# A change to a kernel

A Trainium2 kernel in Tile. Each change is traced through the code before it is run; then its result is given, and at the end why.

## The inputs

From the reference program:

~~~python
kernel_name = 'mk_adj_seq_d2_adj_512_4fa527'
~~~

The reference program's inputs, by name, type and shape:

~~~text
x: float32 [2708, 512]
adj: int32 [2708, 2708]
L0_gnn_Wq: float32 [512, 512]
L0_gnn_bq: float32 [512]
L0_gnn_Wk: float32 [512, 512]
L0_gnn_bk: float32 [512]
L0_gnn_Wv: float32 [512, 512]
L0_gnn_bv: float32 [512]
L0_gnn_Wo: float32 [512, 512]
L0_gnn_bo: float32 [512]
L0_gnn_W1: float32 [2048, 512]
L0_gnn_b1: float32 [2048]
L0_gnn_W2: float32 [512, 2048]
L0_gnn_b2: float32 [512]
L0_gnn_ln1_g: float32 [512]
L0_gnn_ln1_b: float32 [512]
L0_gnn_ln2_g: float32 [512]
L0_gnn_ln2_b: float32 [512]
L1_gnn_Wq: float32 [512, 512]
L1_gnn_bq: float32 [512]
L1_gnn_Wk: float32 [512, 512]
L1_gnn_bk: float32 [512]
L1_gnn_Wv: float32 [512, 512]
L1_gnn_bv: float32 [512]
L1_gnn_Wo: float32 [512, 512]
L1_gnn_bo: float32 [512]
L1_gnn_W1: float32 [2048, 512]
L1_gnn_b1: float32 [2048]
L1_gnn_W2: float32 [512, 2048]
L1_gnn_b2: float32 [512]
L1_gnn_ln1_g: float32 [512]
L1_gnn_ln1_b: float32 [512]
L1_gnn_ln2_g: float32 [512]
L1_gnn_ln2_b: float32 [512]
~~~

## The kernel

This version passes the check below. Parts that the changes do not touch are left out, as marked.

~~~python
from contextlib import ExitStack
import concourse.bass as bass
import concourse.tile as tile
from concourse import mybir
from concourse.masks import make_identity
from concourse._compat import with_exitstack
F32 = mybir.dt.float32
I32 = mybir.dt.int32
U16 = mybir.dt.uint16
BF16 = mybir.dt.bfloat16
AF = mybir.ActivationFunctionType
ALU = mybir.AluOpType
AX = mybir.AxisListType
PSUM = bass.MemoryType.PSUM
DRAM = bass.MemoryType.DRAM
P = 128
DM = 512
NH = 8
DK = DM // NH
FF = 2048
NC = DM // P
NP = NH // 2
NFC = FF // P
TB = 512
KB = 512
EPS = 1e-5
NEG = -1.0e9
LOWEST = -3.0e38
SAFE = 60.0
LIST = 24
SEG = 247
CAPS = (22, 14, 13, 12, 12, 11, 11, 10, 10, 9, 9, 9, 9, 8, 8, 8, 7, 7, 7, 6, 5, 3)
# ... lines 33 to 42 stand in the diff
    N = x.shape[0]
    NT = (N + P - 1) // P
    NKB = (N + KB - 1) // KB
    blocks = [(b, min(TB, N - b)) for b in range(0, N, TB)]
    const = ctx.enter_context(tc.tile_pool(name="const", bufs=1))
    big = ctx.enter_context(tc.tile_pool(name="big", bufs=1))
    dram = ctx.enter_context(tc.tile_pool(name="dram", bufs=1, space=DRAM))
    ident = const.tile([P, P], F32, name="ident")
    make_identity(nc, ident)
    mhalf = const.tile([P, 1], F32, name="mhalf")
    nc.gpsimd.memset(mhalf, -0.5)
    qT_d = dram.tile([DM, N], F32, name="qT_d")
    cT_d = dram.tile([DM, N], F32, name="cT_d")
    x1_d = dram.tile([N, DM], F32, name="x1_d")
    x1T_d = dram.tile([DM, N], F32, name="x1T_d")
    def chunked(ap):
        return ap.rearrange("(c p) n -> p c n", p=P)
    def spread(pool, vec, name):
        t = pool.tile([P, DM], F32, name=name)
        nc.sync.dma_start(out=t, in_=vec.to_broadcast([P, DM]))
        return t
    def project(w, srcT):
        kT = big.tile([P, NP, N], F32, tag="kT", name="kT")
        v = big.tile([P, NT, DM], F32, tag="v", name="v")
        with tc.tile_pool(name="pw", bufs=1) as pw, tc.tile_pool(
            name="px", bufs=3
        ) as px, tc.tile_pool(name="pp", bufs=4, space=PSUM) as pp:
            xs = {}
            def load(i):
                b, bw = blocks[i]
                xs[i] = px.tile([P, NC, TB], F32, tag="xg", name="xg")
                nc.sync.dma_start(out=xs[i][:, :, :bw], in_=chunked(srcT)[:, :, b : b + bw])
# ... lines 75 to 79 left out
            bk = pw.tile([P, NC], F32, name="bk")
            nc.sync.dma_start(out=bk, in_=w["bk"])
            bq = pw.tile([P, NC], F32, name="bq")
# ... lines 83 to 89 left out
                    ps = pp.tile([P, TB], F32, tag="ps", name="ps")
# ... lines 91 to 101 left out
                qs = px.tile([P, NC, TB], F32, tag="qs", name="qs", bufs=2)
                for m in range(NC):
                    ps = pp.tile([P, TB], F32, tag="ps", name="ps")
# ... lines 105 to 118 left out
                    ps = pp.tile([P, TB], F32, tag="ps", name="ps")
# ... lines 120 to 129 left out
    def attend(kT, v):
        with tc.tile_pool(name="aq", bufs=2) as aq, tc.tile_pool(
            name="am", bufs=2
        ) as am, tc.tile_pool(name="asc", bufs=4) as asc, tc.tile_pool(
            name="apt", bufs=6
        ) as apt, tc.tile_pool(name="asm", bufs=4) as asm, tc.tile_pool(
            name="ps_s", bufs=2, space=PSUM
        ) as ps_s, tc.tile_pool(name="ps_t", bufs=2, space=PSUM) as ps_t, tc.tile_pool(
# ... lines 138 to 144 left out
                aj = am.tile([P, N], I32, tag="aj", name="aj", bufs=1)
# ... lines 146 to 148 left out
                dg = asm.tile([P, P], F32, tag="dg", name="dg", bufs=1)
# ... lines 150 to 163 left out
                    ps = ps_s.tile([P, 2, KB], F32, tag="ps", name="ps")
# ... lines 165 to 252 left out
            def finish(t, j, s, rb, ct):
                weigh(t, j, s, rb, ct)
                if j == NP - 1:
                    q0, r = t * P, min(P, N - t * P)
                    nc.gpsimd.dma_start(out=chunked(cT_d)[:, :, q0 : q0 + r], in_=ct[:, :, :r])
# ... lines 258 to 269 left out
    def feed_forward(w, src, dst, dstT):
        w1 = big.tile([P, NC, FF], F32, tag="kT", name="w1")
        w2 = big.tile([P, NFC, DM], F32, tag="v", name="w2")
        with tc.tile_pool(name="fw", bufs=1) as fw, tc.tile_pool(
            name="fx", bufs=2
        ) as fx, tc.tile_pool(name="fh", bufs=NFC) as fh, tc.tile_pool(
            name="fs", bufs=4
        ) as fs, tc.tile_pool(name="ps_o", bufs=2, space=PSUM) as ps_o, tc.tile_pool(
            name="ps_t", bufs=2, space=PSUM
        ) as ps_t, tc.tile_pool(name="ps_f", bufs=3, space=PSUM) as ps_f:
# ... lines 280 to 287 left out
            def load(i):
                b, bw = blocks[i]
                cg = fx.tile([P, NC, TB], F32, tag="cg", name="cg")
                nc.sync.dma_start(out=cg[:, :, :bw], in_=chunked(cT_d)[:, :, b : b + bw])
                xs = []
                for t0 in range(0, bw, P):
                    r = min(P, bw - t0)
                    xt = fs.tile([P, DM], F32, tag="xt", name="xt", bufs=6)
                    nc.sync.dma_start(out=xt[:r], in_=src[b + t0 : b + t0 + r, :])
                    nc.gpsimd.tensor_tensor(xt[:r], xt[:r], bo[:r], ALU.add)
                    xs.append(xt)
                inputs[i] = (cg, xs)
# ... lines 300 to 397 left out
            hs = after_attention(0)
            hT = turn(0, hs)
            for i in range(len(blocks)):
# ... lines 401 to 405 left out
                if more:
                    hT = turn(i + 1, hs_next)
                finish(i, hs, fts)
                if more:
                    hs = hs_next
    for n, w in enumerate(layers):
        last = n == len(layers) - 1
        kT, v = project(w, xT if n == 0 else x1T_d)
        attend(kT, v)
        feed_forward(w, x if n == 0 else x1_d, out if last else x1_d, None if last else x1T_d)
@with_exitstack
def by_edges(ctx: ExitStack, tc: tile.TileContext, x, xT, adj, layers, out, good):
    nc = tc.nc
    N = x.shape[0]
    NT = (N + P - 1) // P
    LW = N - (NT - 1) * P
    NL = len(layers)
    assert len(CAPS) == NT and max(CAPS) < LIST
    by_hand = (mybir.EngineType.PE, mybir.EngineType.Activation, mybir.EngineType.SP)
    ctx.enter_context(tc.manual_schedule(engines=set(by_hand)))
    const = ctx.enter_context(tc.tile_pool(name="const", bufs=1))
    dram = ctx.enter_context(tc.tile_pool(name="dram", bufs=1, space=DRAM))
# ... lines 428 to 436 stand in the diff
    nc.gpsimd.memset(ones, 1.0)
    mhalf = const.tile([P, 1], F32, name="mhalf")
    nc.gpsimd.memset(mhalf, -0.5)
    idx = const.tile([P, NT, LIST], I32, name="idx")
    minus = const.tile([P, NT, LIST], F32, name="minus")
    ident_i = const.tile([P, NT], I32, name="ident_i")
    flags = const.tile([P, 4 + NL], F32, name="flags")
    nc.vector.memset(flags, 1.0)
    kv_d = [dram.tile([N, 2 * DM], F32, name=f"kv_d{n}") for n in range(NL)]
    q_d = [dram.tile([N, DM], F32, name=f"q_d{n}") for n in range(NL)]
    q_own = dram.tile([N, DM], F32, name="q_own")
    zT_d = [None] + [dram.tile([NT, P, NC, P], F32, name=f"zT_d{n}") for n in range(1, NL)]
    xb_d = [None] + [dram.tile([N, DM], F32, name=f"xb_d{n}") for n in range(1, NL)]
    rec_d = dram.tile([N, 32], F32, name="rec_d")
    def chunked(ap):
        return ap.rearrange("(c p) n -> p c n", p=P)
    def matrix(w, name, tag):
        src = chunked(w[name])
        t = wts.tile([P, src.shape[1], src.shape[2]], F32, tag=tag, name=tag)
        k = max(1, src.shape[1] // 4)
        for c in range(0, src.shape[1], k):
            nc.sync.dma_start(out=t[:, c : c + k, :], in_=src[:, c : c + k, :])
        return t
    def row(w, name, tag=None):
        t = rows.tile([P, DM], F32, tag=tag or name, name=name)
        nc.sync.dma_start(out=t, in_=w[name].to_broadcast([P, DM]))
        return t
    def given_column(w, name):
        t = small.tile([P, NC], F32, tag=name, name=name, bufs=1)
        nc.sync.dma_start(out=t, in_=w[name])
# ... lines 467 to 739 stand in the diff
        nc.sync.dma_start(out=q_own[g * P : g * P + r, :], in_=xr[:r])
    def checked():
        longer = small.tile([P, NT], F32, tag="longer", name="longer", bufs=1)
        for g in range(NT):
            nc.gpsimd.tensor_copy(longer[:, g : g + 1], minus[:, g, CAPS[g] : CAPS[g] + 1])
        most = small.tile([P, 1], F32, tag="most", name="most", bufs=1)
        nc.vector.tensor_reduce(most, longer, AX.X, ALU.max)
        nc.vector.tensor_scalar(flags[:, 1:2], most, 0.0, None, ALU.is_lt)
        least = small.tile([P, 2], F32, tag="least", name="least", bufs=1)
        nc.vector.memset(least, 0.0)
        nc.vector.tensor_reduce(least[:, 0:1], minus[:, : NT - 1, 0], AX.X, ALU.min)
        nc.vector.tensor_copy(least[:LW, 1:2], minus[:LW, NT - 1, 0:1])
        nc.vector.tensor_scalar(flags[:, 2:4], least, 0.0, None, ALU.is_equal)
    def fetch(n, to, table, g):
        r = size(g)
        if n == 0:
            gather(to[:r], table, ident_i[:r, g : g + 1])
        else:
            nc.sync.dma_start(out=to[:r], in_=table[g * P : g * P + r, :])
    def gather(to, table, s):
        nc.gpsimd.indirect_dma_start(
            out=to,
            out_offset=None,
            in_=table[:, :],
            in_offset=bass.IndirectOffsetOnAxis(ap=s, axis=0),
            bounds_check=N - 1,
            oob_is_err=False,
        )
    def asked(n, g):
        r = size(g)
        q = at.tile([P, DM], F32, tag="q", name="q", bufs=2)
        if n == 0 and g not in blocks[0] + blocks[1]:
            gather(q[:r], q_d[0], ident_i[:r, g : g + 1])
        else:
# ... lines 774 to 780 stand in the diff
        chunks = [(a, b - a) for a, b in zip(cuts, cuts[1:])]
        sc = at.tile([P, LIST, NH], F32, tag="sc", name="sc", bufs=2)
        p = at.tile([P, LIST, NH], F32, tag="p", name="p", bufs=2)
        acc = at.tile([P, SLOTS, DM], F32, tag="acc", name="acc", bufs=2)
        def load(s0, c):
            kv = at.tile([P, SLOTS, 2 * DM], F32, tag="kv", name="kv", bufs=KVB)
            for s in range(s0, s0 + c):
                gather(kv[:r, s - s0, :], kv_d[n], idx[:r, g, s : s + 1])
            return kv
        def weights(kv, s0, c):
            nc.vector.tensor_tensor(
                kv[:r, :c, :DM],
                kv[:r, :c, :DM],
                q[:r].unsqueeze(1).to_broadcast([r, c, DM]),
                ALU.mult,
            )
            nc.vector.tensor_reduce(
                sc[:r, s0 : s0 + c, :],
                kv[:r, :c, :DM].rearrange("p s (h d) -> p s h d", d=DK),
                AX.X,
                ALU.add,
            )
        def weigh(kv, s0, c):
# ... lines 804 to 808 left out
            for i in range(1, c):
                for h in range(NH):
                    hd = slice(h * DK, (h + 1) * DK)
                    nc.scalar.activation(
# ... lines 813 to 815 left out
                        scale=p[:r, s0 + i, h : h + 1],
# ... lines 817 to 828 left out
        before = None
# ... lines 830 to 859 left out
        got[g] = cx
# ... lines 861 to 885 left out
    class Layer:
        def __init__(self, n, w):
            self.n, self.w, self.w1, self.w2 = n, w, [], []
        def load_first(self):
            w = self.w
            self.wo = matrix(w, "Wo", "wo")
            self.bv = column(w, "bv")
            if self.n == 0:
                self.bo = row(w, "bo")
            self.g1 = row(w, "ln1_g")
            self.nb2 = column(w, "b2")
            nc.vector.tensor_scalar(self.nb2, self.nb2, -1.0, None, ALU.mult)
            self.b1 = small.tile([P, NFC], F32, tag="b1", name="b1", bufs=1)
            nc.sync.dma_start(out=self.b1, in_=w["b1"])
        def load_w1(self, j):
            t = wts.tile([P, NC, 2 * P], F32, tag=f"w1_{j}", name="w1")
            nc.sync.dma_start(
                out=t, in_=chunked(self.w["W1"])[:, :, 2 * P * j : 2 * P * (j + 1)]
            )
            self.w1.append(t)
        def load_w2(self, j):
            t = wts.tile([P, 2, DM], F32, tag=f"w2_{j}", name="w2")
            nc.sync.dma_start(out=t, in_=chunked(self.w["W2"])[:, 2 * j : 2 * j + 2, :])
            self.w2.append(t)
        def load_second(self, temp):
            w = self.w
            def sum_of(one, tag, other):
                t, u = row(w, one, tag), temp()
                nc.sync.dma_start(out=u, in_=other.to_broadcast([P, DM]))
                nc.vector.tensor_tensor(t, t, u, ALU.add)
                return t
            self.e1b2 = sum_of("ln1_b", "e1b2", w["b2"])
            self.g2 = row(w, "ln2_g")
            if self.n == NL - 1:
                self.e2 = row(w, "ln2_b", "e2")
            else:
                self.e2 = sum_of("ln2_b", "e2", layers[self.n + 1]["bo"])
# ... lines 923 to 929 left out
        def queries(self, block, pool=None):
            n = self.n
            if pool is not None:
                both = at.tile([P, SLOTS, 2 * DM], F32, tag="kv", name="zTs", bufs=KVB)
# ... lines 934 to 939 left out
                    zT = dn.tile([P, NC, P], F32, tag="zT", name="zT", bufs=1)
# ... lines 941 to 947 left out
        def query(self, g, zT):
            n, r = self.n, size(g)
            q = project(lambda c: zT[:, c, :r], r, self.wq, "q")
            qs = dn.tile([P, DM], F32, tag="row", name="qs", bufs=3)
            nc.vector.scalar_tensor_tensor(
                qs[:r], q[:r], DK**-0.5, self.bq[:r], ALU.mult, ALU.add
            )
            nc.sync.dma_start(out=q_d[n][g * P : g * P + r, :], in_=qs[:r])
        def attended(self, block, got):
            hs = []
            for g in block:
                r = size(g)
                cx = got.pop(g)
                xb = dn.tile([P, DM], F32, tag="row", name="xb", bufs=3)
                fetch(self.n, xb, x if self.n == 0 else xb_d[self.n], g)
                cT = dn.tile([P, NC, P], F32, tag="cT", name="cT", bufs=2)
                flip(cx, r, cT[:, :, :r], self.bv)
                o = project(lambda c: cT[:, c, :r], r, self.wo, "o")
                h = dn.tile([P, DM], F32, tag="h", name="h", bufs=4)
                nc.vector.tensor_tensor(h[:r], o[:r], xb[:r], ALU.add)
                if self.n == 0:
                    nc.vector.tensor_tensor(h[:r], h[:r], self.bo[:r], ALU.add)
                norm(h, r, self.g1, self.e1b2)
                hs.append(h)
            return hs
# ... lines 973 to 980 left out
        def feed_forward(self, block, hs, hT):
# ... lines 982 to 1015 left out
            for g, a, h in zip(block, accs, hs):
# ... lines 1017 to 1020 left out
                if self.n == NL - 1:
                    nc.gpsimd.indirect_dma_start(
                        out=out,
                        out_offset=bass.IndirectOffsetOnAxis(ap=ident_i[:r, g : g + 1], axis=0),
                        in_=z[:r],
                        in_offset=None,
                        bounds_check=N - 1,
                        oob_is_err=False,
                    )
                zs.append(z)
            yield zs
        def keys_values(self, block, zs):
            n = self.n + 1
            kvs = at.tile([P, SLOTS, 2 * DM], F32, tag="kv", name="kvs", bufs=KVB)
            for i, (g, z) in enumerate(zip(block, zs)):
                r = size(g)
                zT = dn.tile([P, NC, P], F32, tag="cT", name="zT", bufs=2)
                if r < P:
                    nc.gpsimd.memset(zT, 0.0)
                flip(z, r, zT[:, :, :r], self.nbo)
                kv = kvs[:, i, :]
                k = project(lambda c: zT[:, c, :r], r, self.kv[0], "k")
                nc.vector.tensor_tensor(kv[:r, :DM], k[:r], self.bk[:r], ALU.add)
                v = project(lambda c: zT[:, c, :r], r, self.kv[1], "v")
                nc.scalar.copy(kv[:r, DM:], v[:r])
                nc.gpsimd.indirect_dma_start(
                    out=kv_d[n][:, :],
                    out_offset=bass.IndirectOffsetOnAxis(ap=ident_i[:r, g : g + 1], axis=0),
                    in_=kv[:r],
                    in_offset=None,
                    bounds_check=N - 1,
                    oob_is_err=False,
# ... lines 1053 to 1098 stand in the diff
            more = k + 1 < NB
            asking = iter(())
# ... lines 1101 to 1107 stand in the diff
                if f in (0, 3, 6, 9):
                    next(asking, None)
# ... lines 1110 to 1117 stand in the diff
                    nxt.load_w1(f // 2)
                    if f > 2:
                        nxt.load_w2(f // 2 - 1)
                if f == 5 and behind:
                    now.keys_values(*behind)
# ... lines 1123 to 1154 stand in the diff
    nc.tensor.matmul(pr[:1, :1], ones[:, :1], held, start=True, stop=True)
    nc.vector.tensor_copy(good, pr[:1, :1])
def gnn_transformer(tc: tile.TileContext, x, xT, adj, layers, out):
    nc = tc.nc
    with tc.tile_pool(name="result", bufs=1) as result:
        good = result.tile([1, 1], F32, name="good")
        by_edges(tc, x, xT, adj, layers, out, good)
        redo = result.tile([1, 1], I32, name="redo")
        nc.vector.tensor_scalar(redo, good, P - 0.5, None, ALU.is_lt)
        again = nc.values_load(redo[0:1, 0:1], min_val=0, max_val=1)
        with tc.If(again > 0):
            by_rows(tc, x, xT, adj, layers, out)
_MATRICES = ("Wq", "Wk", "Wv", "Wo", "W1", "W2")
_COLUMNS = ("bq", "bk", "b1")
_ROWS = ("bv", "bo", "b2", "ln1_g", "ln1_b", "ln2_g", "ln2_b")
def kernel(**inputs):
# ... lines 1171 to 1173 left out
    from concourse import mybir as _mybir
    from concourse.bass_utils import run_bass_kernel_spmd as _run
# ... lines 1176 to 1180 left out
        return nc.dram_tensor(name, a.shape, _mybir.dt.from_np(a.dtype), kind="ExternalInput").ap()
    x = _np.asarray(inputs["x"])
    xa, xTa = given("in_x", x), given("in_xT", x.T)
    adj = given("in_adj", _np.asarray(inputs["adj"]))
# ... lines 1185 to 1199 left out
~~~

## The check

Each version is built for the chip and then run in the instruction-level simulator with its race detector on. The run must end, and the outputs must be finite and agree with the reference within bounds. A version can fail by a data race, a semaphore race, a deadlock, NaN or inf, wrong values, a read of memory that it has not written, or a refusal by the build. The simulator fills memory that was never written with NaN and refuses most reads of bytes that still belong to an earlier tile. Tile gives a tile its slot at its first write; tiles of one tag take their slots in the order in which the code first writes them, while other ready work may be reordered; a deadlock over slots is found when the kernel is built.

## Change 1, to the kernel above

~~~diff
--- before.py
+++ after.py
@@ -33,10 +33,12 @@
 SLOTS = 2
 KVB = 5
 CXB = 3
-AHEAD = 4
-LEAD = 1.5
-RANKED = 15
-OWN = 18
+AHEAD = 7
+XB, XBS = 256, 11
+LEAD = 1.3
+RANKED = 18
+QT = 6
+OWN = 6
 @with_exitstack
 def by_rows(ctx: ExitStack, tc: tile.TileContext, x, xT, adj, layers, out):
     nc = tc.nc
@@ -428,9 +430,11 @@
     wts = ctx.enter_context(tc.tile_pool(name="wts", bufs=1))
     rows = ctx.enter_context(tc.tile_pool(name="rows", bufs=1))
     small = ctx.enter_context(tc.tile_pool(name="small", bufs=4))
+    dn = ctx.enter_context(tc.tile_pool(name="dn", bufs=2))
     ps_a = ctx.enter_context(tc.tile_pool(name="ps_a", bufs=1, space=PSUM))
     ps_f = ctx.enter_context(tc.tile_pool(name="ps_f", bufs=2, space=PSUM))
     ps = ctx.enter_context(tc.tile_pool(name="ps", bufs=4, space=PSUM))
+    at = None
     ident = const.tile([P, P], F32, name="ident")
     make_identity(nc, ident)
     ones = const.tile([P, P], F32, name="ones")
@@ -467,273 +471,287 @@
         return t
     def turned_row(col, name, scale):
         t = rows.tile([P, DM], F32, tag=name, name=name)
+        dg = dn.tile([P, NC, P], F32, tag="row", name="dg", bufs=3)
+        for c in range(NC):
+            nc.vector.tensor_scalar(
+                dg[:, c, :], ident, col[:, c : c + 1], scale, ALU.mult, ALU.mult
+            )
+        yield t
         pr = ps.tile([P, DM], F32, tag="g", name="pr")
         for c in range(NC):
-            dg = small.tile([P, P], F32, tag="dg", name="dg", bufs=1)
-            nc.vector.tensor_scalar(dg, ident, col[:, c : c + 1], scale, ALU.mult, ALU.mult)
-            nc.tensor.matmul(pr[:, c * P : (c + 1) * P], ones, dg, start=True, stop=True)
+            nc.tensor.matmul(pr[:, c * P : (c + 1) * P], ones, dg[:, c, :], start=True, stop=True)
         nc.vector.tensor_copy(t, pr)
-        return t
     def project(xs, r, wm, name):
         o = ps.tile([P, DM], F32, tag="g", name=name)
         for c in range(NC):
             nc.tensor.matmul(o[:r], xs(c), wm[:, c, :], start=(c == 0), stop=(c == NC - 1))
         return o
+    def finish(steps):
+        for _ in steps:
+            pass
     def column(w, name):
         t = small.tile([P, NC], F32, tag=name, name=name, bufs=1)
         nc.sync.dma_start(out=t, in_=w[name].rearrange("o (c p) -> p (o c)", p=P))
         return t
     def size(g):
         return min(P, N - g * P)
-    def first(w, meanwhile):
-        with tc.tile_pool(name="pa", bufs=2) as pa:
-            codes = [pa.tile([P, N], F32, tag=f"code{i}", name="code", bufs=1) for i in range(2)]
-            def halves(code, kind, i):
-                return code.bitcast(kind).rearrange("p (n two) -> p n two", two=2)[:, :, i]
-            for code in codes:
-                nc.gpsimd.iota(
-                    halves(code, U16, 0),
-                    [[1, N]],
-                    base=1,
-                    channel_multiplier=0,
-                    allow_small_or_imprecise_dtypes=True,
-                )
-            diag = pa.tile([P, P], I32, tag="diag", name="diag", bufs=1)
-            nc.gpsimd.tensor_copy(diag, ident)
-            parts = [(m, min(SEG, N - m)) for m in range(0, N, SEG)]
-            eighth = pa.tile([P, NT, len(parts)], F32, tag="eighth", name="eighth", bufs=1)
-            nc.gpsimd.memset(eighth[:, NT - 1, :], 0.0)
-            top = pa.tile([P, NT, LIST], F32, tag="top", name="top", bufs=1)
-            nc.gpsimd.memset(top[:, NT - 1, :], 0.0)
-            rec = pa.tile([P, NT, 32], F32, tag="rec", name="rec", bufs=1)
-            nc.gpsimd.memset(rec, 0.0)
+    def lists_of(pa):
+        codes = [pa.tile([P, N], F32, tag=f"code{i}", name="code", bufs=1) for i in range(2)]
+        def halves(code, kind, i):
+            return code.bitcast(kind).rearrange("p (n two) -> p n two", two=2)[:, :, i]
+        for code in codes:
             nc.gpsimd.iota(
-                rec[:, :, LIST : LIST + 1],
-                [[P, NT], [1, 1]],
-                base=0,
-                channel_multiplier=1,
-                allow_small_or_imprecise_dtypes=True,
-            )
-            by = pa.tile([P, LIST], F32, tag="by", name="by", bufs=1)
-            nc.gpsimd.iota(
-                by,
-                [[-1, LIST]],
-                base=LIST,
+                halves(code, U16, 0),
+                [[1, N]],
+                base=1,
                 channel_multiplier=0,
                 allow_small_or_imprecise_dtypes=True,
             )
-            tri = pa.tile([P, P], F32, tag="tri", name="tri", bufs=1)
-            nc.gpsimd.affine_select(
-                tri,
-                ones,
-                [[1, P]],
-                ALU.is_gt,
-                0.0,
-                base=0,
-                channel_multiplier=-1,
-            )
-            new = pa.tile([P, NT, 32], F32, tag="new", name="new", bufs=1)
-            nc.gpsimd.memset(new, 0.0)
-            nc.gpsimd.dma_start(
-                out=rec_d[: (NT - 1) * P, :].rearrange("(g p) c -> p g c", p=P),
-                in_=new[:, : NT - 1, :],
-            )
-            nc.gpsimd.dma_start(out=rec_d[(NT - 1) * P :, :], in_=new[:LW, NT - 1, :])
-            def lists(t):
-                q0, r = t * P, size(t)
-                aj = pa.tile([P, N], I32, tag="aj", name="aj")
-                nc.sync.dma_start(out=aj[:r], in_=adj[q0 : q0 + r, :])
-                nc.gpsimd.tensor_tensor(
-                    aj[:r, q0 : q0 + r], aj[:r, q0 : q0 + r], diag[:r, :r], ALU.add
+        diag = pa.tile([P, P], I32, tag="diag", name="diag", bufs=1)
+        nc.gpsimd.tensor_copy(diag, ident)
+        parts = [(m, min(SEG, N - m)) for m in range(0, N, SEG)]
+        eighth = pa.tile([P, NT, len(parts)], F32, tag="eighth", name="eighth", bufs=1)
+        nc.gpsimd.memset(eighth[:, NT - 1, :], 0.0)
+        top = pa.tile([P, NT, LIST], F32, tag="top", name="top", bufs=1)
+        nc.gpsimd.memset(top[:, NT - 1, :], 0.0)
+        rec = pa.tile([P, NT, 32], F32, tag="rec", name="rec", bufs=1)
+        nc.gpsimd.memset(rec, 0.0)
+        nc.gpsimd.iota(
+            rec[:, :, LIST : LIST + 1],
+            [[P, NT], [1, 1]],
+            base=0,
+            channel_multiplier=1,
+            allow_small_or_imprecise_dtypes=True,
+        )
+        by = pa.tile([P, LIST], F32, tag="by", name="by", bufs=1)
+        nc.gpsimd.iota(
+            by,
+            [[-1, LIST]],
+            base=LIST,
+            channel_multiplier=0,
+            allow_small_or_imprecise_dtypes=True,
+        )
+        tri = pa.tile([P, P], F32, tag="tri", name="tri", bufs=1)
+        nc.gpsimd.affine_select(
+            tri,
+            ones,
+            [[1, P]],
+            ALU.is_gt,
+            0.0,
+            base=0,
+            channel_multiplier=-1,
+        )
+        new = pa.tile([P, NT, 32], F32, tag="new", name="new", bufs=1)
+        nc.gpsimd.memset(new, 0.0)
+        nc.gpsimd.dma_start(
+            out=rec_d[: (NT - 1) * P, :].rearrange("(g p) c -> p g c", p=P),
+            in_=new[:, : NT - 1, :],
+        )
+        nc.gpsimd.dma_start(out=rec_d[(NT - 1) * P :, :], in_=new[:LW, NT - 1, :])
+        def lists(t):
+            q0, r = t * P, size(t)
+            aj = pa.tile([P, N], I32, tag="aj", name="aj")
+            nc.sync.dma_start(out=aj[:r], in_=adj[q0 : q0 + r, :])
+            nc.gpsimd.tensor_tensor(
+                aj[:r, q0 : q0 + r], aj[:r, q0 : q0 + r], diag[:r, :r], ALU.add
+            )
+            code = codes[t % 2]
+            nc.scalar.activation(halves(code, BF16, 1)[:r], aj[:r], AF.Square)
+            tops = pa.tile([P, len(parts), 8], F32, tag="tops", name="tops")
+            for k, (m, mw) in enumerate(parts):
+                nc.vector.max(out=tops[:r, k, :], in_=code[:r, m : m + mw])
+            nc.gpsimd.tensor_copy(eighth[:r, t, :], tops[:r, :, 7])
+            left = tops.rearrange("p k e -> p (k e)")
+            for k in range(0, LIST, 8):
+                nc.vector.max(out=top[:r, t, k : k + 8], in_=left[:r])
+                if k + 8 < LIST:
+                    cb = pa.tile([P, len(parts) * 8], F32, tag="cb", name="cb")
+                    nc.vector.match_replace(
+                        out=cb[:r],
+                        in_to_replace=top[:r, t, k : k + 8],
+                        in_values=left[:r],
+                        imm_value=0.0,
+                    )
+                    left = cb
+        def ranked():
+            big = lambda name: pa.tile([P, NT, LIST], F32, tag=name, name=name, bufs=1)
+            has = big("has")
+            nc.vector.tensor_scalar(has, top, 0.5, None, ALU.is_gt)
+            low = top.bitcast(U16).rearrange("p t (e two) -> p t e two", two=2)[:, :, :, 0]
+            count = pa.tile([P, NT], F32, tag="count", name="count", bufs=1)
+            nc.vector.tensor_reduce(count, has, AX.X, ALU.add)
+            hot = big("hot")
+            nc.vector.tensor_tensor(
+                hot,
+                count.unsqueeze(2).to_broadcast([P, NT, LIST]),
+                by.unsqueeze(1).to_broadcast([P, NT, LIST]),
+                ALU.is_equal,
+            )
+            before = big("before")
+            half = NT // 2
+            halved = lambda big: big.rearrange("p (h t) e -> p h t e", h=2)
+            b2, h2 = halved(before), halved(hot)
+            nc.vector.memset(b2[:, :, 0, :], 0.0)
+            for t in range(1, half):
+                nc.vector.tensor_tensor(
+                    b2[:, :, t, :], b2[:, :, t - 1, :], h2[:, :, t - 1, :], ALU.add
                 )
-                code = codes[t % 2]
-                nc.scalar.activation(halves(code, BF16, 1)[:r], aj[:r], AF.Square)
-                tops = pa.tile([P, len(parts), 8], F32, tag="tops", name="tops")
-                for k, (m, mw) in enumerate(parts):
-                    nc.vector.max(out=tops[:r, k, :], in_=code[:r, m : m + mw])
-                nc.gpsimd.tensor_copy(eighth[:r, t, :], tops[:r, :, 7])
-                left = tops.rearrange("p k e -> p (k e)")
-                for k in range(0, LIST, 8):
-                    nc.vector.max(out=top[:r, t, k : k + 8], in_=left[:r])
-                    if k + 8 < LIST:
-                        cb = pa.tile([P, len(parts) * 8], F32, tag="cb", name="cb")
-                        nc.vector.match_replace(
-                            out=cb[:r],
-                            in_to_replace=top[:r, t, k : k + 8],
-                            in_values=left[:r],
-                            imm_value=0.0,
-                        )
-                        left = cb
-            def ranked():
-                big = lambda name: pa.tile([P, NT, LIST], F32, tag=name, name=name, bufs=1)
-                has = big("has")
-                nc.vector.tensor_scalar(has, top, 0.5, None, ALU.is_gt)
-                low = top.bitcast(U16).rearrange("p t (e two) -> p t e two", two=2)[:, :, :, 0]
-                count = pa.tile([P, NT], F32, tag="count", name="count", bufs=1)
-                nc.vector.tensor_reduce(count, has, AX.X, ALU.add)
-                hot = big("hot")
+            a2 = pa.tile([P, 2, LIST], F32, tag="sum0", name="sum0", bufs=1)
+            nc.vector.tensor_tensor(a2, b2[:, :, half - 1, :], h2[:, :, half - 1, :], ALU.add)
+            nc.vector.tensor_tensor(
+                b2[:, 1, :, :],
+                b2[:, 1, :, :],
+                a2[:, 0, :].unsqueeze(1).to_broadcast([P, half, LIST]),
+                ALU.add,
+            )
+            a = pa.tile([P, LIST], F32, tag="sum1", name="sum1", bufs=1)
+            nc.vector.tensor_tensor(a, a2[:, 0, :], a2[:, 1, :], ALU.add)
+            run = pa.tile([P, LIST], F32, tag="run0", name="run0", bufs=1)
+            nc.vector.memset(run[:, 0:1], 0.0)
+            nc.vector.tensor_copy(run[:, 1:], a[:, : LIST - 1])
+            step, k = 1, 1
+            while step < LIST:
+                nxt = pa.tile([P, LIST], F32, tag=f"run{k}", name=f"run{k}", bufs=1)
+                nc.vector.tensor_copy(nxt[:, :step], run[:, :step])
                 nc.vector.tensor_tensor(
-                    hot,
-                    count.unsqueeze(2).to_broadcast([P, NT, LIST]),
-                    by.unsqueeze(1).to_broadcast([P, NT, LIST]),
-                    ALU.is_equal,
+                    nxt[:, step:], run[:, step:], run[:, : LIST - step], ALU.add
                 )
-                before = big("before")
-                half = NT // 2
-                halved = lambda big: big.rearrange("p (h t) e -> p h t e", h=2)
-                b2, h2 = halved(before), halved(hot)
-                nc.vector.memset(b2[:, :, 0, :], 0.0)
-                for t in range(1, half):
-                    nc.vector.tensor_tensor(
-                        b2[:, :, t, :], b2[:, :, t - 1, :], h2[:, :, t - 1, :], ALU.add
+                run, step, k = nxt, 2 * step, k + 1
+            nc.vector.tensor_tensor(
+                before, before, run.unsqueeze(1).to_broadcast([P, NT, LIST]), ALU.add
+            )
+            at = pa.tile([P, NT], F32, tag="at", name="at", bufs=1)
+            for h in range(2):
+                ts = slice(h * half, (h + 1) * half)
+                pr = ps.tile([P, DM], F32, tag="g", name="pr")
+                w = half * LIST
+                nc.tensor.matmul(
+                    pr[:, :w],
+                    tri,
+                    hot[:, ts, :].rearrange("p t e -> p (t e)"),
+                    start=True,
+                    stop=False,
+                )
+                nc.tensor.matmul(
+                    pr[:, :w],
+                    ones,
+                    before[:, ts, :].rearrange("p t e -> p (t e)"),
+                    start=False,
+                    stop=True,
+                )
+                nc.vector.tensor_tensor(
+                    hot[:, ts, :].rearrange("p t e -> p (t e)"),
+                    hot[:, ts, :].rearrange("p t e -> p (t e)"),
+                    pr[:, :w],
+                    ALU.mult,
+                )
+                nc.vector.tensor_reduce(at[:, ts], hot[:, ts, :], AX.X, ALU.add)
+            ranks = pa.tile([P, NT], I32, tag="ranks", name="ranks", bufs=1)
+            nc.vector.tensor_copy(ranks, at)
+            nc.vector.tensor_tensor(rec[:, :, :LIST], has, low, ALU.mult)
+            moved = []
+            for t in range(NT):
+                r = size(t)
+                move = nc.gpsimd.indirect_dma_start(
+                    out=rec_d[:, :],
+                    out_offset=bass.IndirectOffsetOnAxis(ap=ranks[:r, t : t + 1], axis=0),
+                    in_=rec[:r, t, :],
+                    in_offset=None,
+                    bounds_check=N - 1,
+                    oob_is_err=False,
+                )
+                tc.declare_no_dep(move.ins, group="moved", reason="no two tokens have one rank")
+                tc.add_to_no_dep_group("moved", move.ins)
+                moved.append(move)
+            back = nc.sync.dma_start(
+                out=new[:, : NT - 1, :],
+                in_=rec_d[: (NT - 1) * P, :].rearrange("(g p) c -> p g c", p=P),
+            )
+            rest = nc.sync.dma_start(out=new[:LW, NT - 1, :], in_=rec_d[(NT - 1) * P :, :])
+            for load in (back, rest):
+                for move in moved:
+                    tc.add_manual_dep(
+                        load.ins,
+                        move.ins.name,
+                        mybir.DependencyInfo(
+                            mybir.DependencyClass.Sync, mybir.DependencyReason.DATA
+                        ),
+                        reason="every list is in its place",
                     )
-                a2 = pa.tile([P, 2, LIST], F32, tag="sum0", name="sum0", bufs=1)
-                nc.vector.tensor_tensor(a2, b2[:, :, half - 1, :], h2[:, :, half - 1, :], ALU.add)
-                nc.vector.tensor_tensor(
-                    b2[:, 1, :, :],
-                    b2[:, 1, :, :],
-                    a2[:, 0, :].unsqueeze(1).to_broadcast([P, half, LIST]),
-                    ALU.add,
-                )
-                a = pa.tile([P, LIST], F32, tag="sum1", name="sum1", bufs=1)
-                nc.vector.tensor_tensor(a, a2[:, 0, :], a2[:, 1, :], ALU.add)
-                run = pa.tile([P, LIST], F32, tag="run0", name="run0", bufs=1)
-                nc.vector.memset(run[:, 0:1], 0.0)
-                nc.vector.tensor_copy(run[:, 1:], a[:, : LIST - 1])
-                step, k = 1, 1
-                while step < LIST:
-                    nxt = pa.tile([P, LIST], F32, tag=f"run{k}", name=f"run{k}", bufs=1)
-                    nc.vector.tensor_copy(nxt[:, :step], run[:, :step])
-                    nc.vector.tensor_tensor(
-                        nxt[:, step:], run[:, step:], run[:, : LIST - step], ALU.add
-                    )
-                    run, step, k = nxt, 2 * step, k + 1
-                nc.vector.tensor_tensor(
-                    before, before, run.unsqueeze(1).to_broadcast([P, NT, LIST]), ALU.add
-                )
-                at = pa.tile([P, NT], F32, tag="at", name="at", bufs=1)
-                for h in range(2):
-                    ts = slice(h * half, (h + 1) * half)
-                    pr = ps.tile([P, DM], F32, tag="g", name="pr")
-                    w = half * LIST
-                    nc.tensor.matmul(
-                        pr[:, :w],
-                        tri,
-                        hot[:, ts, :].rearrange("p t e -> p (t e)"),
-                        start=True,
-                        stop=False,
-                    )
-                    nc.tensor.matmul(
-                        pr[:, :w],
-                        ones,
-                        before[:, ts, :].rearrange("p t e -> p (t e)"),
-                        start=False,
-                        stop=True,
-                    )
-                    nc.vector.tensor_tensor(
-                        hot[:, ts, :].rearrange("p t e -> p (t e)"),
-                        hot[:, ts, :].rearrange("p t e -> p (t e)"),
-                        pr[:, :w],
-                        ALU.mult,
-                    )
-                    nc.vector.tensor_reduce(at[:, ts], hot[:, ts, :], AX.X, ALU.add)
-                ranks = pa.tile([P, NT], I32, tag="ranks", name="ranks", bufs=1)
-                nc.vector.tensor_copy(ranks, at)
-                nc.vector.tensor_tensor(rec[:, :, :LIST], has, low, ALU.mult)
-                moved = []
-                for t in range(NT):
-                    r = size(t)
-                    move = nc.gpsimd.indirect_dma_start(
-                        out=rec_d[:, :],
-                        out_offset=bass.IndirectOffsetOnAxis(ap=ranks[:r, t : t + 1], axis=0),
-                        in_=rec[:r, t, :],
-                        in_offset=None,
-                        bounds_check=N - 1,
-                        oob_is_err=False,
-                    )
-                    tc.declare_no_dep(move.ins, group="moved", reason="no two tokens have one rank")
-                    tc.add_to_no_dep_group("moved", move.ins)
-                    moved.append(move)
-                back = nc.sync.dma_start(
-                    out=new[:, : NT - 1, :],
-                    in_=rec_d[: (NT - 1) * P, :].rearrange("(g p) c -> p g c", p=P),
-                )
-                rest = nc.sync.dma_start(out=new[:LW, NT - 1, :], in_=rec_d[(NT - 1) * P :, :])
-                for load in (back, rest):
-                    for move in moved:
-                        tc.add_manual_dep(
-                            load.ins,
-                            move.ins.name,
-                            mybir.DependencyInfo(
-                                mybir.DependencyClass.Sync, mybir.DependencyReason.DATA
-                            ),
-                            reason="every list is in its place",
-                        )
-                nc.vector.tensor_copy(ident_i, new[:, :, LIST])
-                nc.vector.tensor_scalar(
-                    idx, new[:, :, :LIST], 1.0, 1.0, ALU.max, ALU.subtract
-                )
-                nc.vector.tensor_scalar(
-                    minus, new[:, :, :LIST], 0.0, NEG, ALU.is_equal, ALU.mult
-                )
-                most = pa.tile([P, 1], F32, tag="most", name="most", bufs=1)
-                nc.vector.tensor_reduce(most, eighth, AX.XY, ALU.max)
-                nc.vector.tensor_scalar(flags[:, 0:1], most, 0.5, None, ALU.is_le)
-            xg = {}
-            def load(i):
-                b, bw = i * TB, min(TB, N - i * TB)
-                xg[i] = pa.tile([P, NC, TB], F32, tag="xg", name="xg")
-                nc.sync.dma_start(out=xg[i][:, :, :bw], in_=chunked(xT)[:, :, b : b + bw])
-            def tokens(t):
-                i, c0 = t * P // TB, t * P % TB
-                return lambda c: xg[i][:, c, c0 : c0 + size(t)]
-            cols = given_column(w, "bq"), given_column(w, "bk")
-            load(0)
-            wk = matrix(w, "Wk", "wk")
-            bq = turned_row(cols[0], "bq", DK**-0.5)
-            bk = turned_row(cols[1], "bk", 1.0)
-            wv = matrix(w, "Wv", "wv")
-            lists(0)
-            wq = matrix(w, "Wq", "wq")
-            done, made = 1, []
-            def written():
-                t, kv, qs = made.pop(0)
-                r = size(t)
-                nc.scalar.dma_start(out=kv_d[0][t * P : t * P + r, :], in_=kv[:r])
-                nc.scalar.dma_start(out=q_d[0][t * P : t * P + r, :], in_=qs[:r])
+            nc.gpsimd.tensor_copy(ident_i, new[:, :, LIST])
+            nc.gpsimd.tensor_scalar(idx, new[:, :, :LIST], 1.0, 1.0, ALU.max, ALU.subtract)
+            nc.gpsimd.tensor_scalar(
+                minus, new[:, :, :LIST], 0.0, NEG, ALU.is_equal, ALU.mult
+            )
+            most = pa.tile([P, 1], F32, tag="most", name="most", bufs=1)
+            nc.vector.tensor_reduce(most, eighth, AX.XY, ALU.max)
+            nc.vector.tensor_scalar(flags[:, 0:1], most, 0.5, None, ALU.is_le)
+        return lists, ranked
+    def first(w, meanwhile):
+        nonlocal at
+        xg = []
+        def load():
+            i = len(xg)
+            b = i % XBS * XB
+            bw = min(XB, N - b)
+            t = wts.tile([P, NC, XB], F32, tag=f"w1_{5 + i % 3}", name="xg")
+            nc.sync.dma_start(out=t[:, :, :bw], in_=chunked(xT)[:, :, b : b + bw])
+            xg.append(t)
+        def tokens(t, again):
+            i, c0 = t * P // XB, t * P % XB
+            if c0 == 0 and len(xg) < 2 * XBS:
+                load()
+            xs = xg[i + again * XBS]
+            return lambda c: xs[:, c, c0 : c0 + size(t)]
+        cols = given_column(w, "bq"), given_column(w, "bk")
+        load()
+        wk = matrix(w, "Wk", "wk")
+        turning = turned_row(cols[1], "bk", 1.0)
+        bk = next(turning)
+        finish(turning)
+        wv = matrix(w, "Wv", "wv")
+        with tc.tile_pool(name="pa", bufs=2) as pa:
+            lists, ranked = lists_of(pa)
+            done, before = 0, None
             for t in range(NT):
-                if t % (TB // P) == 1 and (t + 3) * P < N:
-                    load(t * P // TB + 1)
-                while done < min(NT, 1 + LEAD * (t + 1)):
-                    lists(done)
-                    done += 1
                 if t == RANKED:
                     ranked()
                 r = size(t)
-                xs = tokens(t)
-                kv = pa.tile([P, 2 * DM], F32, tag="kvs", name="kvs")
+                xs = tokens(t, 0)
+                kv = wts.tile([P, 2 * DM], F32, tag=f"w2_{5 + t % 3}", name="kvs")
                 k = project(xs, r, wk, "k")
                 nc.vector.tensor_tensor(kv[:r, :DM], k[:r], bk[:r], ALU.add)
                 v = project(xs, r, wv, "v")
                 nc.scalar.copy(kv[:r, DM:], v[:r])
-                q = project(xs, r, wq, "q")
-                qs = pa.tile([P, DM], F32, tag="qs", name="qs")
-                nc.vector.scalar_tensor_tensor(
-                    qs[:r], q[:r], DK**-0.5, bq[:r], ALU.mult, ALU.add
-                )
-                made.append((t, kv, qs))
-                own = OWN <= t < OWN + 2
-                while len(made) > (0 if own or t in (RANKED, NT - 1) else 1):
-                    written()
-                meanwhile(t, lambda: pa.tile([P, DM], F32, tag="qs", name="temp"))
-                for g in blocks[t - OWN] if own else ():
-                    own_queries(pa, g, bq, wq)
-    def own_queries(pool, g, bq, wq):
+                if before:
+                    nc.scalar.dma_start(**before)
+                before = dict(out=kv_d[0][t * P : t * P + r, :], in_=kv[:r])
+                if t == 0:
+                    load()
+                while done < min(NT, 1 + LEAD * t):
+                    lists(done)
+                    done += 1
+                if t == QT:
+                    wq = matrix(w, "Wq", "wq")
+                    turning = turned_row(cols[0], "bq", DK**-0.5)
+                    bq = next(turning)
+                    finish(turning)
+            nc.scalar.dma_start(**before)
+        at = ctx.enter_context(tc.tile_pool(name="at", bufs=2))
+        for t in range(NT):
+            r = size(t)
+            q = project(tokens(t, 1), r, wq, "q")
+            qs = dn.tile([P, DM], F32, tag="row", name="qs", bufs=3)
+            nc.vector.scalar_tensor_tensor(qs[:r], q[:r], DK**-0.5, bq[:r], ALU.mult, ALU.add)
+            nc.sync.dma_start(out=q_d[0][t * P : t * P + r, :], in_=qs[:r])
+            for g in blocks[t - OWN] if OWN <= t < OWN + 2 else ():
+                own_queries(g, bq, wq)
+            meanwhile(t)
+    def own_queries(g, bq, wq):
         r = size(g)
-        xr = pool.tile([P, DM], F32, tag="qs", name="xr")
+        xr = dn.tile([P, DM], F32, tag="row", name="xr", bufs=3)
         gather(xr[:r], x, ident_i[:r, g : g + 1])
-        zT = pool.tile([P, 2 * DM], F32, tag="kvs", name="xrT")[:, :DM]
-        zT = zT.rearrange("p (c t) -> p c t", t=P)
+        zT = dn.tile([P, NC, P], F32, tag="cT", name="zT", bufs=2)
         flip(xr, r, zT[:, :, :r])
         q = project(lambda c: zT[:, c, :r], r, wq, "q")
         nc.vector.scalar_tensor_tensor(xr[:r], q[:r], DK**-0.5, bq[:r], ALU.mult, ALU.add)
@@ -774,7 +792,7 @@
             table = q_own if n == 0 else q_d[n]
             nc.sync.dma_start(out=q[:r], in_=table[g * P : g * P + r, :])
         return q
-    def attention(n, at, peak, g, q, got):
+    def attention(n, peak, g, q, got):
         r, S = size(g), CAPS[g]
         k = (S + SLOTS - 1) // SLOTS
         cuts = [-(-S * i // k) for i in range(k + 1)]
@@ -1053,46 +1071,63 @@
                 )
                 nc.sync.dma_start(out=zT_d[n][g], in_=zT)
                 nc.sync.dma_start(out=xb_d[n][g * P : g * P + r, :], in_=z[:r])
-    stack = ctx.enter_context(ExitStack())
     now = Layer(0, layers[0])
-    def meanwhile(t, temp):
-        if t == RANKED:
-            now.load_first()
-            now.load_second(temp)
-        if t > RANKED + 1 and len(now.w1) < NFC // 2:
-            for _ in range(3):
-                if len(now.w1) < NFC // 2:
-                    now.load_w1(len(now.w1))
-                    now.load_w2(len(now.w2))
     blocks = [(NT - 1, NT - 2)] + [
         (i, NT - 3 - i) for i in (*range(5, 8), *range(5), *range(8, NT // 2 - 1))
     ]
     NB = len(blocks)
     order = [g for block in blocks for g in block]
+    def attend(n, got):
+        peak = small.tile([P, NT], F32, tag="peak", name="peak", bufs=1)
+        nc.vector.memset(peak, 0.0)
+        q = asked(n, order[0])
+        for i, g in enumerate(order):
+            after = asked(n, order[i + 1]) if i + 1 < NT else None
+            yield from attention(n, peak, g, q, got)
+            q = after
+        nc.vector.tensor_reduce(flags[:, 4 + n : 5 + n], peak, AX.X, ALU.max)
+        nc.vector.tensor_scalar(
+            flags[:, 4 + n : 5 + n], flags[:, 4 + n : 5 + n], SAFE, None, ALU.is_le
+        )
+    def through(k):
+        while blocks[k][-1] not in got:
+            next(ahead)
+    got = {}
+    ahead = attend(0, got)
+    early = {}
+    def meanwhile(t):
+        if t == 1:
+            now.load_first()
+        if t == 3:
+            now.load_second(temp)
+        if t > 3 and len(now.w2) < 5:
+            (now.load_w2 if len(now.w2) < len(now.w1) else now.load_w1)(len(now.w2))
+        if t > OWN + 1 and len(got) < CXB:
+            next(ahead)
+        if t == NT - 2:
+            through(0)
+            early[0] = now.attended(blocks[0], got)
+    def temp():
+        return dn.tile([P, DM], F32, tag="row", name="temp", bufs=3)
     first(layers[0], meanwhile)
-    dn = stack.enter_context(tc.tile_pool(name="dn", bufs=2))
-    at = stack.enter_context(tc.tile_pool(name="at", bufs=2))
+    for j in range(len(now.w1), NFC // 2):
+        now.load_w1(j)
+        now.load_w2(j)
     behind, pool = None, []
     for n in range(NL):
         last = n == NL - 1
         nxt = None if last else Layer(n + 1, layers[n + 1])
-        peak = small.tile([P, NT], F32, tag="peak", name="peak", bufs=1)
-        nc.vector.memset(peak, 0.0)
-        got = {}
-        def attend():
-            q = asked(n, order[0])
-            for i, g in enumerate(order):
-                after = asked(n, order[i + 1]) if i + 1 < NT else None
-                yield from attention(n, at, peak, g, q, got)
-                q = after
-        ahead = attend()
-        def through(k):
-            while blocks[k][-1] not in got:
-                next(ahead)
-        through(0)
-        while pool:
-            now.query(*pool.pop(0))
-        hs = now.attended(blocks[0], got)
+        if n > 0:
+            got = {}
+            ahead = attend(n, got)
+            through(0)
+            while pool:
+                now.query(*pool.pop(0))
+            for k in range(4, AHEAD):
+                finish(now.queries(blocks[k]))
+            hs = now.attended(blocks[0], got)
+        else:
+            hs = early[0]
         hT = now.turned(blocks[0], hs)
         behind = None
         for k, block in enumerate(blocks):
@@ -1101,7 +1136,7 @@
             if n > 0 and k + AHEAD < NB:
                 asking = now.queries(blocks[k + AHEAD])
             for f, zs in enumerate(now.feed_forward(block, hs, hT)):
-                steps = 1 + (n > 0 and f % 2)
+                steps = 1 + (f % (4 if n == 0 else 2) == 1)
                 while f < NFC and len(got) < CXB - 1 and steps:
                     next(ahead, None)
                     steps -= 1
@@ -1110,8 +1145,14 @@
                 if not last and k == 0 and f == 1:
                     now.load_next()
                 if not last and k == 0 and f == 8:
-                    now.bk = turned_row(now.cols[1], "bk", 1.0)
-                    nxt.bq = turned_row(now.cols[0], "bq", DK**-0.5)
+                    turning = [
+                        turned_row(now.cols[1], "bk", 1.0),
+                        turned_row(now.cols[0], "bq", DK**-0.5),
+                    ]
+                    now.bk, nxt.bq = [next(turn) for turn in turning]
+                if not last and k == 0 and f == 10:
+                    for turn in turning:
+                        finish(turn)
                 if k == 1 and n == 0 and f == 8:
                     checked()
                 if not last and not more and f % 2 and f < NFC:
@@ -1123,32 +1164,27 @@
                     behind = None
                 if not last and not more and f in (7, 9):
                     i = f - 7
-                    for _ in nxt.queries(blocks[i] + blocks[i + 1], pool):
-                        pass
+                    finish(nxt.queries(blocks[i] + blocks[i + 1], pool))
                 if more and f == 11:
                     through(k + 1)
                     hs_next = now.attended(blocks[k + 1], got)
                 if not last and not more and f == 6:
                     nxt.load_first()
-            for _ in asking:
-                pass
+            finish(asking)
             if not last:
                 behind = (block, zs)
             if more:
                 hs = hs_next
                 hT = now.turned(blocks[k + 1], hs)
+        finish(ahead)
         if not last:
             nxt.wq = now.wq
-            for _ in range(4):
+            for _ in range(2):
                 nxt.query(*pool.pop(0))
             now.keys_values(*behind)
             nxt.load_w2(NFC // 2 - 1)
-            nxt.load_second(lambda: dn.tile([P, DM], F32, tag="row", name="temp", bufs=3))
+            nxt.load_second(temp)
             now = nxt
-        nc.vector.tensor_reduce(flags[:, 4 + n : 5 + n], peak, AX.X, ALU.max)
-        nc.vector.tensor_scalar(
-            flags[:, 4 + n : 5 + n], flags[:, 4 + n : 5 + n], SAFE, None, ALU.is_le
-        )
     held = small.tile([P, 1], F32, tag="held", name="held", bufs=1)
     nc.vector.tensor_reduce(held, flags, AX.X, ALU.min)
     pr = ps.tile([P, DM], F32, tag="g", name="pr")
~~~

### Trace

1. The diff, in order.
- Constants: `AHEAD` 4→7, new `XB, XBS = 256, 11`, `LEAD` 1.3, `RANKED` 18, `QT` 6, `OWN` 6.
- Pool `dn` opens early. `at` starts as None and opens inside `first`, after `pa` closes.
- `turned_row` becomes a generator with one [P, NC, P] `dg` under `dn` tag "row". `finish` is new.
- `lists_of(pa)` holds the list code. `ident_i`, `idx` and `minus` move from Vector to GpSimd.
- `first` makes two passes over tokens. x chunks use tags `w1_5..7`, kv rows use `w2_5..7`, and queries come in pass two.
- `own_queries` uses `dn` tags "row" and "cT". `attention` loses its `at` argument.
- `attend(n, got)` and `through` move out. `meanwhile` loads weights, steps attention and computes `early[0]`.
- For n > 0, `finish(now.queries(blocks[k]))` runs for k in 4..6.
- The two `turned_row` calls split across f == 8 and f == 10.
- Feed-forward steps change, and the layer tail runs `for _ in range(2): nxt.query(*pool.pop(0))` in place of 4. The peak flags move into `attend`.

2. Sizes. `CAPS` has 22 entries, so NT = 22 and N lies in 2689..2816; `XBS` = 11 gives 11·256 = 2816, which covers N. NB = 1 + 3 + 5 + 2 = 11 blocks. `order` begins 21, 20, 5, 14, 6, 13.

3. Does an x chunk overwrite one still needed? `load()` makes xg[0], `tokens(0, 0)` makes xg[1], and the t == 0 tail makes xg[2]. `tokens(2, 0)` makes xg[3] in tag `w1_5`, whose old tile xg[0] was last read at t = 1. At t = 20, xg[12] is made and xg[10] is read; they use `w1_5` and `w1_6`. In pass two, t = 0 loads xg[13] into xg[10]'s tag and reads xg[11]. At t = 16, xg[21] is loaded, and `len(xg) < 2 * XBS` stops it there. t = 20 reads xg[21]. Each reuse follows the last reader in code order, so this closes. A tile is 4·256·4 = 4096 bytes, the same as `w1`.

4. Do the kv rows survive until stored? kv of t is stored at t + 1 by `nc.scalar.dma_start(**before)`, and its tag returns at t + 3. The last one is stored after the loop. `load_w2(5..7)` comes after `first`. Meanwhile only `w1_0..4` and `w2_0..4` are loaded: ten calls alternate at t = 4..13 until `len(now.w2) < 5` fails. Closed.

5. Are all lists ready for `ranked()` at t = 18? At the end of t = 16 the bound is 1 + 1.3·16 = 21.8, so `done` reaches 22. Closed. The `back` and `rest` loads keep their manual edges to every move.

6. New GpSimd operands: `new` is F32 in SBUF, and `idx` and `minus` are in SBUF. None is in PSUM, which the Trainium skill's PSUM page forbids GpSimd. `new` is written by the memset and the two loads before these reads. The Trainium skill does not say whether this `tensor_scalar` form is allowed on GpSimd, so a small doubt remains.

7. Do the two waiting `dg` tiles jam tag "row" (3 slots)? They are written at f == 8 and read at f == 10. The next `xb` comes at f == 11 in `attended`. For k = 0, n = 0, `asking` is empty. Tag "row" has a third slot anyway. Rows `bk` and `bq` get their first write after the f == 10 matmuls, past every old reader printed. Closed.

8. Queries in layer 0. `own_queries` runs at t = 6 for (21, 20) and at t = 7 for (5, 14); `next(ahead)` starts at t = 8. `asked(0, g)` for those four reads `q_own`, already written. Who writes the fifth? `asked(0, 6)` gathers from `q_d[0]` over all rows, and it is called when i = 3 begins, which is when attention over group 5 has ended. Chunks of groups 21, 20 and 5 number 2 + 3 + 6 = 11. If `attention` yields once per chunk and not after `got[g] = cx`, the twelfth call, at t = 19, makes that gather while rows of t = 20 and 21 are unwritten. The yields are in left-out lines, so this stays possible only.

9. Queries in layer 1. Who writes `q_d[1]` before it is read? The only printed writer is `query`: `nc.sync.dma_start(out=q_d[n][g * P : g * P + r, :], in_=qs[:r])`, one group per call. The pool is filled by `nxt.queries(blocks[i] + blocks[i + 1], pool)` at f = 7 (blocks 0, 1) and f = 9 (blocks 2, 3). The lines that append are left out, but `query(*pool.pop(0))` takes one `(g, zT)`, and a [P, 2, 1024] "zTs" tile holds four 512-wide zT. In order the entries are 21, 20, 5, 14, and so on.

10. The tail of layer 0 now runs `range(2)`, so `q_d[1]` holds groups 21 and 20 only. Layer 1 then runs `ahead = attend(n, got)` and `through(0)` before `while pool: now.query(...)`. Inside `attend`:
- before the loop: `q = asked(1, 21)`;
- i = 0: `after = asked(1, 20)`, then attention over 21;
- i = 1: `after = asked(n, order[i + 1])` = `asked(1, 5)`, and only then attention over 20.

`through(0)` cannot stop before 20 is in `got`, so `asked(1, 5)` is always issued within it, wherever `attention` yields.

11. Could `asked(1, 5)` take another source? With n = 1 the gather branch is off, `table = q_d[n]`, and the load reads rows 640..767 of `q_d[1]`. The write of those rows is the first `query` popped after `through(0)`. A read before a write in code order is a write-after-read edge, so the framework keeps the read first. The reader gets DRAM that nothing has written. The removed count of 4 covered 21, 20, 5 and 14, enough for this look-ahead even if the last `next` runs on into i = 2.

12. Could another writer fill these rows earlier? The `finish(now.queries(blocks[k]))` lines run after `through(0)` and cover blocks 4..6. `asking` serves `blocks[k + AHEAD]`, later still. `nxt.wq = now.wq` is set only just before the two tail queries, so pool filling at f = 7 and 9 cannot have projected with it. No printed line fills rows 640..767. This needs at least two layers; the `d2` in the kernel name and the `NL` handling point that way.

13. Weighing. Steps 3 to 5 and 7 close. Step 8 is a possible unwritten read in layer 0, met earlier if real. Steps 10 to 12 give one that every schedule meets: `q` of group 5 in layer 1 loaded from unwritten `q_d[1]`. Never-written memory is filled with NaN, so a NaN report is the near alternative. The forecast is a read of never-written memory.

Verdict before the run: it reads memory that it has not written, or goes out of bounds (chance of passing: 7 in 100).

### Result

The version produced NaN or inf.

~~~text
NonfiniteError: q_d1_104 has 65536 nan elements, 100%
~~~

## Trying a fix

Steps 10 to 12: `q_d1_104` is the layer-1 query table, and 65536 = 128·512 at 100% is one whole unwritten group, matching group 5. The count `range(2)` set it off; a repair must also cover group 14, likely asked within the same `through(0)`.

~~~diff
--- before.py
+++ after.py
@@ -1180,5 +1180,5 @@
         if not last:
             nxt.wq = now.wq
-            for _ in range(2):
+            for _ in range(4):
                 nxt.query(*pool.pop(0))
             now.keys_values(*behind)
~~~

Four queries write groups 21, 20, 5 and 14 before layer 1 starts, so every load that `through(0)` can issue follows its write, even if its last `next` enters attention over group 5. The pool holds fewer entries meanwhile, so its tiles press less on tag "kv". Blocks 2 to 6 are written right after. The remaining risk is a later fault in layer 1 that this one hid, or a left-out line; it weighs little. Chance of passing: 80 in 100.

The patched version passed the check.

The run confirms that four stored groups suffice in the simulator; the patched version was not run on a chip. The patch cures the fault and gives up one part of the change, the tail trimmed to two queries. "must also cover group 14" is too strong: that load, and the lighter press on tag "kv", rest on guessed left-out lines. Draining the whole pool in that tail would also store group 5 in time (not run).

## Why change 1 failed

The deciding rule is the framework's: dependencies follow code order, so a load traced before its store reads the old bytes. Before the change `through(0)` also preceded the pool loop, but `range(4)` had stored groups 21, 20, 5 and 14 by then. A chip would be harmed too: the group would attend with whatever that DRAM scratch held (not run).

The trace in hindsight. The cause was right, but the reported kind was missed: step 13 says "The forecast is a read of never-written memory", while the check reported NaN, which that step had named as the near alternative. Steps 10 and 11 decided it. The name `q_d1` settles step 12's doubt about two layers. Step 8's possible early gather from `q_d[0]` rested on left-out yields; the patched version has the same lines and passed, so no NaN came of it. Step 6's doubt about GpSimd `tensor_scalar` is settled for the build and simulator by the same pass. Step 9 guessed the pool's append lines; the pass with four tail queries fits that guess.

To carry over. When a change trims how many results are produced before a generator with look-ahead is advanced, count the furthest item the generator asks for, here `order[i + 1]`, and check that its store stands earlier in the code.
